# A change to a kernel

A Trainium2 kernel in raw Bass. Each change is traced through the code before it is run; then its result is given, and at the end why.

## The inputs

From the reference program:

~~~python
kernel_name = 'mk_vit_tower_cls_d2_tok_img256_r4_a3536b'
~~~

The reference program's inputs, by name, type and shape:

~~~text
x: float32 [32, 64, 64, 1]
cls_tok: float32 [1, 1, 64]
L0_tok_p_w: float32 [32, 3]
L0_tok_p_b: float32 [32]
L0_tok_fw: float32 [4, 2, 32, 32, 12, 12, 2]
L0_tok_w1_w: float32 [4, 32, 32]
L0_tok_w1_b: float32 [4, 32]
L0_tok_w2_w: float32 [4, 32, 32]
L0_tok_w2_b: float32 [4, 32]
L0_tok_q1_w: float32 [4, 32]
L0_tok_q1_b: float32 [4]
L0_tok_q2_w: float32 [1, 4]
L0_tok_q2_b: float32 [1]
L0_attn_Wq_comp: float32 [64, 64]
L0_attn_Wkv_comp: float32 [64, 64]
L0_attn_Wqc: float32 [64, 48]
L0_attn_Wqr: float32 [64, 16]
L0_attn_Wkc: float32 [64, 48]
L0_attn_Wkr: float32 [64, 16]
L0_attn_Wv: float32 [64, 64]
L0_ffn_attention_mask: float32 [8, 1, 1, 1024]
L0_ffn_wr: float32 [64, 1]
L0_ffn_br: float32 [1]
L0_ffn_w1: float32 [64, 256]
L0_ffn_b1: float32 [256]
L0_ffn_w2: float32 [256, 64]
L0_ffn_b2: float32 [64]
L1_ffn_Wq_pk: float32 [64, 512]
L1_ffn_pk_keys: float32 [2, 64, 8, 32]
L1_ffn_Wq: float32 [64, 512]
L1_ffn_keys_table: float32 [32768, 64]
L1_ffn_values_table: float32 [32768, 64]
L1_ffn_Wo: float32 [512, 64]
~~~

## The kernel

This version passes the check below. Parts that the changes do not touch are left out, as marked.

~~~python
from contextlib import ExitStack
import numpy as np
import concourse.bass as bass
from concourse import mybir
F32 = mybir.dt.float32
U32 = mybir.dt.uint32
BF16 = mybir.dt.bfloat16
ALU = mybir.AluOpType
ACT = mybir.ActivationFunctionType
AX = mybir.AxisListType
B = 32
S = 64
CH = 32
LAYERS = 4
KY = 12
KX = 24
NQ = 4
T = S + 1
PAIRS = B // 2
CHUNKS = 4
PPC = PAIRS // CHUNKS
BPC = B // CHUNKS
OG = CH // 4
YH = 2
KYP = KY // 2
MODES = KYP * KX
N = BPC * S
CONSTS = {}
def _part(name, array):
    CONSTS[name] = np.asarray(array, np.float64)
def _tables():
# ... lines 32 to 64 left out
    _part("eye32", np.tile(np.eye(32), (4, 1)))
# ... lines 66 to 95 left out
COL = {}
# ... lines 97 to 100 left out
CONST_COLS = _at
def const_table():
    t = np.zeros((128, CONST_COLS), np.float32)
    for n, a in CONSTS.items():
        c, r, w = COL[n]
        t[:r, c:c + w] = a
    return t
def grow(ap, axis, n):
    shape = list(ap.shape)
    return ap.unsqueeze(axis).to_broadcast(shape[:axis] + [n] + shape[axis:])
def wait_for(m, eng, sem, value):
    eng.wait_ge(sem, value)
    if not isinstance(value, int):
        eng.sem_inc(m["waits"], 1)
def spectrum_of_input(nc, io, m):
    with ExitStack() as ctx:
        def sb(name, shape):
            return ctx.enter_context(nc.sbuf_tensor(name, shape, F32))
        def sem(name):
            return ctx.enter_context(nc.semaphore(name))
# ... lines 121 to 138 left out
        bank = [ctx.enter_context(nc.psum_tensor(f"prep_bank{i}", [128, 512], F32)) for i in range(2)]
# ... lines 140 to 145 left out
        SMALL = 11
        HEAD_IN, HEAD_W, SHARE, FWD_Y, TURN_X, FWD_X, TURN_K, SPREAD = 0, 1, 2, 10, 14, 15, 17, 19
        with nc.Block() as block:
# ... lines 149 to 169 left out
            def _(pool):
                nc.gpsimd.memset(m["mix1"][:, :, :], 0.0)
                nc.gpsimd.memset(m["inv_in"][:, :, :, :], 0.0)
                nc.gpsimd.memset(m["mix2"][:, :, :], 0.0).then_inc(zeroed, 1)
            @block.tensor
            def _(pe):
# ... lines 176 to 214 left out
                for y in range(KYP):
                    for half in range(2):
                        step = SPREAD + 2 * y + half
                        pe.wait_ge(taken, step - 1)
                        pe.matmul(bank[step % 2][:, 0:384], pick_x[:, y].rearrange("p a o -> p (a o)"),
                                  x0t[:, 12 * half:12 * half + 12, :].rearrange("p k b -> p (k b)"), start=True, stop=False)
                        kk = k + y * KX + 12 * half
                        pe.matmul(bank[step % 2][:, 0:384], pick_c[:, :, :].rearrange("p a o -> p (a o)"),
                                  grow(cst[0:12, kk:kk + 12], 2, B), start=False, stop=True).then_inc(filled, 1)
            @block.vector
            def _(dve):
# ... lines 226 to 270 left out
BLOCKS = 12
BM = MODES // BLOCKS
BN = BM * B
PLAN_MIX, PLAN_TURN = 2 * BLOCKS, 2 * PAIRS
HEADPART = PLAN_MIX + BLOCKS + PLAN_TURN
FULL, SHORT = 48, 32
TAIL = BLOCKS
ITEMS = HEADPART + CHUNKS * FULL + TAIL
ACT_ITEMS = (HEADPART + 1) // 2 + CHUNKS * FULL // 2
DVE_ITEMS = ITEMS - ACT_ITEMS
def by_act(j):
    return j // 2 + 1
def by_dve(j):
    return (j + 1) // 2
def fourier_layers(nc, io, m):
    with ExitStack() as ctx:
        def sb(name, shape):
            return ctx.enter_context(nc.sbuf_tensor(name, shape, F32))
        def sem(name):
            return ctx.enter_context(nc.semaphore(name))
# ... lines 291 to 304 left out
        bank = [ctx.enter_context(nc.psum_tensor(f"bank{i}", [128, 512], F32)) for i in range(8)]
# ... lines 306 to 322 left out
        def C(name, rows=128):
            c, _, w = COL[name]
            return cst[0:rows, c:c + w]
        def bases(l):
            return l * ITEMS, l * ACT_ITEMS + 1, l * DVE_ITEMS + 1
        def chunk_bases(l, ch, size):
            f, a, d = bases(l)
            return f + HEADPART + ch * size, a + by_act(HEADPART - 1) + ch * (size // 2), d + by_dve(HEADPART - 1) + ch * (size // 2)
        def pe_layer(pe, l, last):
            f, a, d = bases(l)
            def taken(j, a=a, d=d):
                wait_for(m, pe, ta, a + by_act(j))
                if j > 0:
                    wait_for(m, pe, td, d + by_dve(j))
            def slot(j, a=a, d=d):
                if j < 4:
                    if j == 0:
                        wait_for(m, pe, ta, a)
                        wait_for(m, pe, td, d)
                elif j % 2 == 0:
                    wait_for(m, pe, ta, a + by_act(j - 4))
                else:
                    wait_for(m, pe, td, d + by_dve(j - 4))
            wait_for(m, pe, signed, l + 1)
# ... lines 347 to 374 left out
            assert j == HEADPART
            size = SHORT if last else FULL
            with pe.Fori(0, CHUNKS) as ch:
                pe_chunk(pe, l, ch, last, size)
# ... lines 379 to 387 left out
        def pe_chunk(pe, l, ch, last, size):
            f, a, d = chunk_bases(l, ch, size)
            n = l * CHUNKS + ch
            def taken(j):
                wait_for(m, pe, ta, a + by_act(j))
                if j > 0:
                    wait_for(m, pe, td, d + by_dve(j))
            def slot(j):
                if j == 0:
                    wait_for(m, pe, ta, a)
                    wait_for(m, pe, td, d)
                elif j >= 4 and j % 2 == 0:
                    wait_for(m, pe, ta, a + by_act(j - 4))
                elif j >= 4:
                    wait_for(m, pe, td, d + by_dve(j - 4))
            def b(j):
                return ring[j % 4]
            j = 0
            for p in range(PPC):
                rhs = inv_in[0:112, bass.ds(ch * PPC + p, 1)].rearrange("p a k o -> p (a k o)")
                for c in range(2):
                    slot(j)
                    pe.matmul(b(j)[:, 0:384], C("inv_x_im" if c else "inv_x_re", 112), rhs).then_inc(full, 1)
                    j += 1
            taken(j - 1)
# ... lines 413 to 420 left out
            def inv_y(k):
                slot(first + k)
                if k % 2 == 0:
                    taken(8 + k // 2)
                pe.matmul(b(first + k)[:, :], C(f"inv_y{k % 2}", 96), zt[:, k // 2]).then_inc(full, 1)
# ... lines 426 to 428 left out
            for k in range(2 * OG):
# ... lines 430 to 437 left out
                if not last:
                    if h == 0 and og >= 2:
                        wait_for(m, pe, ya if og % 2 == 0 else yd, (l * CHUNKS + ch) * 4 + og // 2)
                    ins = pe.matmul(yb[og % 2][0:96, :], C(f"fwd_y{h}"), r[:, k % 4], start=(h == 0), stop=(h == 1))
                    if h == 1:
# ... lines 443 to 456 left out
            for pp in range(2):
                taken(24 + 8 + 4 * pp + 3)
                for c in range(2):
                    slot(j)
                    names = ("fwd_x_cos", "fwd_x_sin") if c == 0 else ("fwd_x_nsin", "fwd_x_cos")
                    for mem in range(2):
                        for src in range(2):
# ... lines 464 to 478 left out
        def take_layer(e, copy, relu, me, l, last):
            done = (ta, td)[me]
            f, a, d = bases(l)
            def item(j, steps, f=f):
                if j % 2 != me:
                    return
                e.wait_ge(full, f + j + 1)
                for s in steps[:-1]:
                    s()
                steps[-1]().then_inc(done, 1)
# ... lines 489 to 503 left out
            for p in range(PAIRS):
                for half in range(2):
# ... lines 506 to 511 left out
                    j += 1
            size = SHORT if last else FULL
            with e.Fori(0, CHUNKS) as ch:
                take_chunk(e, copy, relu, me, l, ch, last, size)
# ... lines 516 to 528 left out
            def b(j):
                return ring[j % 4]
            def item(j, step):
                if j % 2 != me:
                    return
                e.wait_ge(full, f + j + 1)
                step().then_inc(done, 1)
# ... lines 536 to 544 left out
            def take_y(og):
                if last or og % 2 != me:
                    return
                e.wait_ge(y_full, n * OG + og + 1)
                copy(act_y[:, og], yb[og % 2][0:96, :]).then_inc((ya, yd)[me], 1)
# ... lines 550 to 577 left out
        with nc.Block() as block:
            def load(sp, l):
                src = io["mixw"][bass.ds(l, 1)].rearrange("l p m -> p (l m)")
                sp.dma_start(mixw[:, :, :, :].rearrange("p m c o -> p (m c o)"), src).then_inc(weights_in, 16)
            @block.sync
            def _(sp):
                load(sp, 0)
                with sp.Fori(1, LAYERS) as l:
                    sp.wait_ge(full, (l - 1) * ITEMS + PLAN_MIX)
                    load(sp, l)
            @block.gpsimd
            def _(pool):
                with pool.Fori(0, LAYERS) as l:
                    wait_for(m, pool, weights_in, 16 * l + 16)
                    pool.tensor_scalar(mixw[:, :, 0, :], mixw[:, :, 0, :], C("sign")[:, 0:1], None, ALU.mult).then_inc(signed, 1)
            @block.tensor
            def _(pe):
                with pe.Fori(0, LAYERS - 1) as l:
                    pe_layer(pe, l, False)
                pe_layer(pe, LAYERS - 1, True)
            @block.scalar
            def _(act):
                def copy(o, i):
                    return act.activation(o, i, ACT.Copy)
                def relu(o, i):
                    return act.activation(o, i, ACT.Relu)
                act.sem_inc(ta, 1)
                with act.Fori(0, LAYERS - 1) as l:
                    take_layer(act, copy, relu, 0, l, False)
                take_layer(act, copy, relu, 0, LAYERS - 1, True)
            @block.vector
            def _(dve):
                def relu(o, i):
                    return dve.tensor_scalar(o, i, 0.0, None, ALU.max)
                def small_weights(l):
                    at_l = bass.ds(l, 1)
                    dve.wait_ge(dc_in, 2 * l + 1)
                    dve.tensor_copy(w1[:, :], m["mix1"][:, at_l, :].rearrange("p l o -> p (l o)"))
                    dve.tensor_copy(w2[:, :], m["mix2"][:, at_l, :].rearrange("p l o -> p (l o)"))
                    dve.tensor_scalar(dc[:, 0:1], m["dc1"][:, at_l], float(S), None, ALU.mult)
                    dve.tensor_scalar(dc[:, 1:2], m["dc2"][:, at_l], float(S), None, ALU.mult)
                    dve.tensor_tensor(hw[:, :, :], grow(C("eye32"), 1, OG * NQ),
                                      grow(m["head_w"][:, at_l, :].rearrange("p l c -> p (l c)"), 2, 32), ALU.mult).then_inc(ready, 1)
                for start_at_one in (td, dc_in, q_in):
                    dve.sem_inc(start_at_one, 1)
                with dve.Fori(0, LAYERS - 1) as l:
                    small_weights(l)
                    take_layer(dve, dve.tensor_copy, relu, 1, l, False)
                small_weights(LAYERS - 1)
                take_layer(dve, dve.tensor_copy, relu, 1, LAYERS - 1, True)
def tower_head(nc, io, m):
    with ExitStack() as ctx:
        h, qacc = m["h"], m["qacc"]
        wq = ctx.enter_context(nc.sbuf_tensor("head_out_w", [128, 32], F32))
        q2b = ctx.enter_context(nc.sbuf_tensor("q2b", [S, 1], F32))
        bank = [ctx.enter_context(nc.psum_tensor(f"tok{i}", [128, 512], F32)) for i in range(4)]
        loads = ctx.enter_context(nc.semaphore("head_loads"))
        wready = ctx.enter_context(nc.semaphore("head_w_ready"))
        relued = ctx.enter_context(nc.semaphore("head_relued"))
        full = ctx.enter_context(nc.semaphore("tok_filled"))
        taken = ctx.enter_context(nc.semaphore("tok_taken"))
        with nc.Block() as block:
            @block.sync
            def _(sp):
                sp.dma_start(q2b[:, :], io["q2b"].partition_broadcast(S).rearrange("p a b -> p (a b)")).then_inc(loads, 16)
                sp.dma_start(h[S:T, :, :], grow(io["cls"], 1, B)).then_inc(loads, 16)
                sp.wait_ge(loads, 32)
            @block.vector
            def _(dve):
                c = COL["eye32"][0]
                dve.tensor_scalar(wq[:, :], m["const"][:, c:c + 32], m["q2col"][:, 0:1], None, ALU.mult).then_inc(wready, 1)
                for i in range(4):
                    cols = slice(512 * i, 512 * i + 512)
                    dve.tensor_scalar(qacc[:, :, cols], qacc[:, :, cols], 0.0, None, ALU.max).then_inc(relued, 1)
                dve.wait_ge(loads, 32)
                for i in range(4):
                    dve.wait_ge(full, i + 1)
                    dve.tensor_scalar(h[0:S, 8 * i:8 * i + 8, :].rearrange("p b y -> p (b y)"), bank[i][0:S, :], q2b[:, 0:1], None,
                                      ALU.add).then_inc(taken, 1)
            @block.tensor
            def _(pe):
                pe.wait_ge(wready, 1)
                for i in range(4):
                    pe.wait_ge(relued, i + 1)
                    for b in range(8):
                        for yh in range(2):
                            c = 64 * (8 * i + b)
                            ins = pe.matmul(bank[i][0:S, 64 * b + 32 * yh:64 * b + 32 * yh + 32], qacc[:, yh, c:c + 64], wq[:, :])
                    ins.then_inc(full, 1)
TOK = B * T
GB = 7
GROUPS = [(b, min(GB, B - b)) for b in range(0, B, GB)]
NG = len(GROUPS)
VB = 512 // S
EPS = 1e-5
TINY = 1e-24
NEG = -1e30
KK = T // 2 - 1
HID = 256
TOKC = {}
def _token_tables():
# ... lines 679 to 687 left out
    sin[48:] = np.repeat(np.sin(ang), 2, 0) * np.tile([[-1.0], [1.0]], (half, 1))
    TOKC["rope_cos"] = np.tile(cos, (2, 1))
    TOKC["rope_sin"] = np.tile(sin, (2, 1))
_token_tables()
TCOL = {}
# ... lines 693 to 696 left out
TOKC_COLS = _at
def token_table():
    t = np.zeros((128, TOKC_COLS), np.float32)
    for n, a in TOKC.items():
        c, r, w = TCOL[n]
        t[:r, c:c + w] = a
    return t
def tc(m, name, rows=None):
    c, r, w = TCOL[name]
    return m["tok_const"][0:rows or r, c:c + w]
class Chain:
    def __init__(self, eng, sem, base=0, m=None):
        self.eng, self.sem, self.base, self.n, self.m = eng, sem, base, 0, m
    def __call__(self, ins):
        self.n += 1
        ins.then_inc(self.sem, 1)
        self.eng.wait_ge(self.sem, self.base + self.n)
        if self.m:
            self.eng.sem_inc(self.m["waits"], 1)
def norm_sems(ctx, nc, name):
    return {k: ctx.enter_context(nc.semaphore(f"{name}_{k}")) for k in ("input", "squared", "spread", "rooted", "done", "chain")}
def norm_vector(dve, n, k, link, x, y, sq, s, centre=True):
# ... lines 719 to 725 left out
    if centre:
        dve.tensor_scalar(v, v, 1.0 / S, EPS, ALU.mult, ALU.add).then_inc(n["spread"], 1)
    else:
        dve.tensor_scalar(v, v, TINY, None, ALU.max).then_inc(n["spread"], 1)
    dve.wait_ge(n["rooted"], k)
# ... lines 731 to 734 left out
    link(dve.reciprocal(rec, tmp))
    dve.tensor_tensor(y, y if centre else x, grow(rec, 2, S), ALU.mult).then_inc(n["done"], 1)
    dve.wait_ge(n["done"], k)
def norm_scalar(act, n, k, y, sq, s):
    act.wait_ge(n["input"], k)
    act.activation(sq, y, ACT.Square).then_inc(n["squared"], 1)
    act.wait_ge(n["spread"], k)
    act.activation(s[:, 64:96], s[:, 32:64], ACT.Sqrt).then_inc(n["rooted"], 1)
def turn_tokens(pe, ident, x, bank, full, n=0):
    for g, (b0, nb) in enumerate(GROUPS):
        for i in range(nb):
            ins = pe.transpose(bank[g][0:S, T * i:T * i + T], x[:, b0 + i, :], ident[0:T, 0:T])
        ins.then_inc(full, 1)
def take_turned(act, xt, bank, full, taken):
    for g, (b0, nb) in enumerate(GROUPS):
        act.wait_ge(full, g + 1)
        act.activation(xt[:, T * b0:T * (b0 + nb)], bank[g][0:S, 0:T * nb], ACT.Copy).then_inc(taken, 1)
def attend_sems(ctx, nc, name):
    names = ("scores_full", "scores_taken", "maxed", "shifted", "exped", "summed", "inverted", "probs",
             "turned_full", "turned_taken", "out_full", "out_taken")
    return {k: ctx.enter_context(nc.semaphore(f"{name}_{k}")) for k in names}
# ... lines 756 to 794 left out
def attend_scalar(act, a, k, probs, probs_t, bank):
    act.wait_ge(a["shifted"], k + 1)
    act.activation(probs[:, :, :], probs[:, :, :], ACT.Exp).then_inc(a["exped"], 1)
    for g, (b0, nb) in enumerate(GROUPS):
        act.wait_ge(a["turned_full"], NG * k + g + 1)
        act.activation(probs_t[:, b0:b0 + nb, :].rearrange("p b t -> p (b t)"), bank[g][0:T, 0:T * nb], ACT.Copy)\
           .then_inc(a["turned_taken"], 1)
def latent_attention(nc, io, m):
    with ExitStack() as ctx:
        def sb(name, shape):
            return ctx.enter_context(nc.sbuf_tensor("la_" + name, shape, F32))
        def sem(name):
            return ctx.enter_context(nc.semaphore("la_" + name))
# ... lines 808 to 814 left out
        bank = [ctx.enter_context(nc.psum_tensor(f"la_bank{i}", [128, 512], F32)) for i in range(8)]
# ... lines 816 to 822 left out
            def _(sp):
                sp.dma_start(m["tok_const"][:, :], io["tok_const"]).then_inc(loads, 16)
                sp.dma_start(wdown[:, :, :], io["la_down"]).then_inc(loads, 16)
                sp.dma_start(wup[:, :], io["la_up"]).then_inc(loads, 16)
                sp.wait_ge(loads, 48)
# ... lines 828 to 878 left out
            def _(act):
                norm_scalar(act, n, 1, xn[:, :, :], sq[:, :, :], s)
                act.wait_ge(wfull, 1)
                for i, o in enumerate((0, 128, 64, 192)):
                    act.activation(wq[:, o:o + 64], bank[7][0:S, 64 * i:64 * i + 64], ACT.Copy)
                act.activation(wq[:, 256:320], bank[7][0:S, 256:320], ACT.Copy).then_inc(wtaken, 1)
                take_turned(act, xt, bank, tfull, ttaken)
                for g in range(B // VB):
                    act.wait_ge(vfull, g + 1)
                    act.activation(v[:, VB * g:VB * g + VB, :].rearrange("p b d -> p (b d)"), bank[4 + g][0:T, :], ACT.Copy)\
                       .then_inc(vtaken, 1)
                attend_scalar(act, a, 0, probs, probs_t, bank)
def routed_feed_forward(nc, io, m):
    with ExitStack() as ctx:
        def sb(name, shape):
            return ctx.enter_context(nc.sbuf_tensor("ff_" + name, shape, F32))
        def sem(name):
            return ctx.enter_context(nc.semaphore("ff_" + name))
# ... lines 897 to 902 left out
        bank = [ctx.enter_context(nc.psum_tensor(f"ff_bank{i}", [128, 512], F32)) for i in range(8)]
# ... lines 904 to 910 left out
            def _(sp):
                sp.dma_start(wr[:, :], io["ff_wr"]).then_inc(loads, 16)
                sp.dma_start(br[:, :], io["ff_br"].partition_broadcast(T).rearrange("p a b -> p (a b)")).then_inc(loads, 16)
                sp.dma_start(w1[:, :], io["ff_w1"]).then_inc(loads, 16)
                sp.dma_start(b1[:, :], io["ff_b1"]).then_inc(loads, 16)
                sp.dma_start(w2[:, :, :], io["ff_w2"].rearrange("(i p) d -> p i d", i=2)).then_inc(loads, 16)
                sp.dma_start(b2[:, :], io["ff_b2"]).then_inc(loads, 16)
                sp.wait_ge(loads, 96)
# ... lines 919 to 979 left out
                link(dve.tensor_tensor(ties[:, :, :], ties[:, :, :], grow(tc(m, "before"), 1, B), ALU.mult))
# ... lines 981 to 992 left out
KT = (TOK + 127) // 128
CHN = TOK // 5
def similarity_attention(nc, io, m):
    with ExitStack() as ctx:
        def sb(name, shape):
            return ctx.enter_context(nc.sbuf_tensor("sa_" + name, shape, F32))
        def sem(name):
            return ctx.enter_context(nc.semaphore("sa_" + name))
# ... lines 1001 to 1007 left out
        bank = [ctx.enter_context(nc.psum_tensor(f"sa_bank{i}", [128, 512], F32)) for i in range(8)]
# ... lines 1009 to 1012 left out
        REST = TOK - 128 * (KT - 1)
        with nc.Block() as block:
            @block.gpsimd
            def _(pool):
                pool.memset(ft[:, TOK:], 0.0)
                pool.memset(ftok[:, KT - 1, :], 0.0)
                pool.memset(ftok[:, 0:KT - 1, S:T], 1.0).then_inc(zero, 1)
                pool.wait_ge(zero, 1)
                pool.memset(ftok[0:REST, KT - 1, S:T], 1.0).then_inc(zero, 1)
            @block.tensor
            def _(pe):
# ... lines 1024 to 1026 left out
                for t in range(KT):
                    r = REST if t == KT - 1 else 128
                    ins = pe.transpose(bank[t // 8][0:r, S * (t % 8):S * (t % 8) + S], ft[:, 128 * t:128 * t + r], ident[0:S, 0:S])
                    if t % 8 == 7 or t == KT - 1:
# ... lines 1031 to 1033 left out
                with pe.Fori(0, 5) as c:
                    q = ft[:, bass.ds(c * CHN, CHN)]
                    def score(t):
                        if t >= 3:
                            wait_for(m, pe, exped, c * KT + t - 1)
                        elif t == 0:
                            wait_for(m, pe, exped, c * KT + 1)
                        pe.matmul(bank[t % 3][:, 0:CHN], ft[:, 128 * t:128 * t + 128], q).then_inc(sfull, 1)
# ... lines 1042 to 1059 left out
            def _(act):
                norm_scalar(act, n, 1, xn[:, :, :], sq[:, :, :], s)
                norm_scalar(act, n, 2, xn[:, :, :], sq[:, :, :], s)
                take_turned(act, ft, bank, tfull, ttaken)
                act.sem_inc(exped, 1)
                with act.Fori(0, 5) as c:
                    for t in range(KT):
                        act.wait_ge(sfull, c * KT + t + 1)
                        act.activation(e[:, t % 3, :], bank[t % 3][:, 0:CHN], ACT.Exp).then_inc(exped, 1)
                norm_scalar(act, n, 3, sq[:, :, :], m["probs"][:, :, 0:S], s)
            @block.vector
            def _(dve):
                link = Chain(dve, n["chain"])
                norm_vector(dve, n, 1, link, h[:, :, :], xn[:, :, :], sq[:, :, :], s)
                dve.engine_nop().then_inc(n["input"], 1)
                norm_vector(dve, n, 2, link, xn[:, :, :], xn[:, :, :], sq[:, :, :], s, centre=False)
                dve.wait_ge(zero, 2)
                for g in range(3):
                    dve.wait_ge(ffull, g + 1)
                    k = min(8, KT - 8 * g)
                    r = REST if g == 2 else 128
                    dve.tensor_copy(ftok[0:r, 8 * g:8 * g + k, 0:S], bank[g][0:r, 0:S * k].rearrange("p (t d) -> p t d", d=S))\
                       .then_inc(ftaken, 1)
# ... lines 1083 to 1092 left out
                dve.scalar_tensor_tensor(out=sq[:, :, :], in0=xn[:, :, :], scalar=0.8, in1=att[:, :, 0:S],
                                         op0=ALU.mult, op1=ALU.add).then_inc(n["input"], 1)
                norm_vector(dve, n, 3, link, sq[:, :, :], sq[:, :, :], m["probs"][:, :, 0:S], s, centre=False)
                link(dve.tensor_tensor(h[:, :, :], h[:, :, :], sq[:, :, :], ALU.add))
HEADS = 8
KEYS = 64
TOP = 16
GROUPS_K = 2 * HEADS
TILES = B // 2
DENSE = 3
GH = HEADS - DENSE
SUM_PARTS = ((0, 3), (3, GH))
CHUNKS_K = KEYS ** 2 // 128
BATCHES = CHUNKS_K // 4
BIG = 1e4
UNITS = 2 * HEADS
UNIT_BANKS = ((0, 7), (7, 7), (14, 2))
Q_BANKS = ((0, 3), (3, 3), (6, 2))
def memory_attention(nc, io, m):
    with ExitStack() as ctx:
        def sb(name, shape, dt=F32):
            return ctx.enter_context(nc.sbuf_tensor("me_" + name, shape, dt))
        def sem(name):
            return ctx.enter_context(nc.semaphore("me_" + name))
# ... lines 1117 to 1174 left out
        bank = [ctx.enter_context(nc.psum_tensor(f"me_bank{i}", [128, 512], F32)) for i in range(8)]
        SIM = KVB = (0, 1)
        DS, ATT, OUT = (2, 3), (4, 5, 6), 7
        loads, tfull, ttaken, folded, fold_taken = (sem(x) for x in ("loads", "tfull", "ttaken", "folded", "fold_taken"))
        x_ready, sim_full, sim_ready, sim_used = (sem(x) for x in ("x_ready", "sim_full", "sim_ready", "sim_used"))
        w_shifted, w_exped, posted = sem("w_shifted"), sem("w_exped"), sem("rows_posted")
        slot_free, summed = sem("slot_free"), sem("summed")
# ... lines 1182 to 1184 left out
        LOADS = 10
# ... lines 1186 to 1192 left out
        xq_ready, q_full, q_taken = sem("xq_ready"), sem("q_full"), sem("q_taken")
        vo_full, vo_taken, s_full, s_taken = sem("vo_full"), sem("vo_taken"), sem("scores_full"), sem("scores_taken")
        shifted, exped, p_ready, p_turned, p_taken = (sem(x) for x in ("shifted", "exped", "probs", "probs_turned", "probs_taken"))
        out_full, out_added = sem("out_full"), sem("out_added")
# ... lines 1197 to 1199 left out
        CHOICE = 24
        def choose(dve, u, R, part):
            cls = R == B
            G = HEADS if cls else GH
            before = 0 if part == 1 else 3
            link = Chain(dve, chosen_cls, before) if cls else Chain(dve, chosen, (u - 1) * CHOICE + before, m)
            a, b = slice(0, 8), slice(8, TOP)
            if part == 1:
                wait_for(m, dve, sim_ready, u + 1)
                for g in range(GROUPS_K):
                    ins = dve.max(out=vals[0:R, g, a], in_=sim[0:R, g, :])
# ... lines 1211 to 1253 left out
            for i in range(2):
                H = HEADS if i == 0 else G
                marks = hot[0:R, 0:H * TOP, :]
                link(dve.tensor_tensor(marks, grow(halff[0:R, i, 0:H * TOP], 2, TOP), grow(iota, 1, H * TOP), ALU.is_equal))
                if i == 0 and not cls:
                    with nc.allow_low_precision(reason="counts up to TOP are exact"):
                        link(dve.tensor_reduce(ranks[:, :, 0, :], hot[:, GH * TOP:, :].rearrange("p (h k) i -> p h i k", h=DENSE), AX.X, ALU.add))
                marks = hot[0:R, 0:G * TOP, :]
                marks4 = marks.rearrange("p (h k) i -> p h k i", h=G)
                link(dve.tensor_tensor(marks4, marks4, grow(posb[0:R, HEADS * i:HEADS * i + G, :], 2, TOP), ALU.mult))
                link(dve.tensor_reduce(picked[0:R, i, 0:G * TOP], marks, AX.X, ALU.add))
            if not cls:
                for d in range(DENSE):
# ... lines 1267 to 1278 left out
        def post(dve, u, f):
            hs = slice(*SUM_PARTS[f])
            dve.tensor_copy(wts[:, hs, :], best[:, hs, :])
            dve.tensor_copy(rows[:, hs, :], rows_next[:, hs, :]).then_inc(posted, 1)
        def sum_rows(dve, t, f, post_next):
            if f == 0:
                dve.wait_ge(kv_turned, 2 * t)
            for hd in range(*SUM_PARTS[f]):
                dve.wait_ge(gathered[hd], 16 * TOP * (t + 1))
                dve.tensor_tensor(prod, got[:, hd], grow(wts[:, hd, :], 2, 128), ALU.mult).then_inc(slot_free, 1)
                dve.wait_ge(slot_free, GH + GH * t + hd + 1)
                dve.tensor_reduce(kv[:, hd, :], prod.rearrange("p j c -> p c j"), AX.X, ALU.add).then_inc(summed, 1)
                dve.wait_ge(summed, GH * t + hd + 1)
            if post_next:
                post(dve, t + 2, f)
                dve.wait_ge(posted, 2 * t + 2 + f + 1)
        def dense_turn(pe, t):
            wait_for(m, pe, dense_ready, DENSE * t + DENSE)
            for d in range(DENSE):
                o = slice(128 * d, 128 * d + 128)
                pe.transpose(bank[DS[0]][:, o], below[:, d].rearrange("p i k -> p (i k)"), ident[:, :])
                for k in range(TOP):
                    ins = pe.matmul(bank[DS[1]][:, o], places[:, d, :, k], one[:, :], start=(k == 0), stop=(k == TOP - 1))
            ins.then_inc(dense_turned, 1)
        def split_scalar(act, t):
            D = DENSE * 128
            act.wait_ge(dense_turned, t + 2)
            act.activation(split[0][:, :], bank[DS[0]][:, 0:D], ACT.Copy).then_inc(top_part, 1)
            act.activation(steps_t[:, :], bank[DS[1]][:, 0:D], ACT.Copy)
        def split_vector(dve, t):
            dve.wait_ge(top_part, t + 1)
            dve.tensor_tensor(left[:, :], bank[DS[0]][:, 0:DENSE * 128], split[0][:, :], ALU.subtract).then_inc(rest1, 1)
        def split_scalar_low(act, t):
            act.wait_ge(rest1, t + 1)
            act.activation(split[1][:, :], left[:, :], ACT.Copy).then_inc(mid_part, 1)
        def split_vector_low(dve, t):
            dve.wait_ge(mid_part, t + 1)
            dve.tensor_tensor(split[2][:, :], left[:, :], split[1][:, :], ALU.subtract).then_inc(low_part, 1)
            if not isinstance(t, int) or t > 0:
                dve.wait_ge(dense_taken, DENSE * t)
            dve.tensor_copy(inv_z[:, :], total[:, GH:]).then_inc(inv_ready, 1)
            dve.wait_ge(inv_ready, t + 1)
        def dense_tensor(pe, t, d, after_out=False):
            first = (DENSE * t + d) * BATCHES
            tokens = slice(128 * d, 128 * d + 128)
            def marks(b):
                if b >= 2:
                    wait_for(m, pe, penalty_made, first + b - 1)
                for i in range(4):
                    ins = pe.matmul(bank[SIM[b % 2]][:, 128 * i:128 * i + 128], spread[:, 4 * b + i, :], steps_t[:, tokens])
                ins.then_inc(marks_full, 1)
            def scores(b):
                if b >= 2:
                    wait_for(m, pe, wt_made, first + b - 1)
                for i in range(4):
                    for k in range(3):
                        pe.matmul(bank[DS[b % 2]][:, 128 * i:128 * i + 128], spread[:, 4 * b + i, :], split[k][:, tokens],
                                  start=(i == 0 and k == 0), stop=False)
            marks(0)
            if d == 0:
                wait_for(m, pe, low_part, t + 1)
            scores(0)
            for b in range(BATCHES):
                if b + 1 < BATCHES:
                    marks(b + 1)
                wait_for(m, pe, penalty_made, first + b + 1)
                pe.matmul(bank[DS[b % 2]][:, :], minus[:, :], penalty[:, b % 2], start=False, stop=True).then_inc(ds_full, 1)
                if b + 1 < BATCHES:
                    scores(b + 1)
                wait_for(m, pe, wt_made, first + b + 1)
                if b == 0:
                    wait_for(m, pe, dense_taken, DENSE * t + d)
                    if after_out:
                        wait_for(m, pe, out_added, t + 1)
                for i in range(4):
                    ins = pe.matmul(bank[OUT][:, 128 + 128 * d:256 + 128 * d], wt[:, b % 2, 128 * i:128 * i + 128], tab[:, d, 4 * b + i, :],
                                    start=(b == 0 and i == 0), stop=(b == BATCHES - 1 and i == 3))
                ins.then_inc(dense_summed, 1)
        def dense_scalar(act, t, d):
            first = (DENSE * t + d) * BATCHES
            def penal(b):
                act.wait_ge(marks_full, first + b + 1)
                act.activation(penalty[:, b % 2], bank[SIM[b % 2]][:, :], ACT.Relu, bias=threshold[:, 0:1], scale=-BIG).then_inc(penalty_made, 1)
            penal(0)
            for b in range(BATCHES):
                if b + 1 < BATCHES:
                    penal(b + 1)
                act.wait_ge(ds_full, first + b + 1)
                if b >= 2:
                    act.wait_ge(dense_summed, first + b - 1)
                act.activation(wt[:, b % 2], bank[DS[b % 2]][:, :], ACT.Exp).then_inc(wt_made, 1)
            act.wait_ge(dense_summed, first + BATCHES)
            act.wait_ge(inv_ready, t + 1)
            act.activation(kv[:, GH + d, :], bank[OUT][:, 128 + 128 * d:256 + 128 * d], ACT.Copy, scale=inv_z[:, d:d + 1])\
               .then_inc(dense_taken, 1)
        def attend_a(dve, t):
            for g, (u0, nu) in enumerate(UNIT_BANKS):
                dve.wait_ge(s_full, 3 * t + g + 1)
                dve.tensor_tensor(probs[:, u0:u0 + nu, :], bank[ATT[g]][0:T, 0:T * nu].rearrange("p (u t) -> p u t", t=T),
                                  grow(tc(m, "causal"), 1, nu), ALU.add).then_inc(s_taken, 1)
            dve.wait_ge(s_taken, 3 * t + 3)
            dve.tensor_reduce(mx[:, :], probs[:, :, :], AX.X, ALU.max).then_inc(attending, 1)
            dve.wait_ge(attending, 3 * t + 1)
            dve.tensor_tensor(probs[:, :, :], probs[:, :, :], grow(mx[:, :], 2, T), ALU.subtract).then_inc(shifted, 1)
        def attend_b(dve, t):
            dve.wait_ge(exped, t + 1)
            dve.tensor_reduce(z[:, :], probs[:, :, :], AX.X, ALU.add).then_inc(attending, 1)
            dve.wait_ge(attending, 3 * t + 2)
            dve.reciprocal(z[:, :], z[:, :]).then_inc(attending, 1)
            dve.wait_ge(attending, 3 * t + 3)
            dve.tensor_tensor(probs[:, :, :], probs[:, :, :], grow(z[:, :], 2, T), ALU.mult).then_inc(p_ready, 1)
        def attend_c(dve, t):
            dve.wait_ge(out_full, t + 1)
            hb = h[:, bass.ds(2 * t, 2), :]
            dve.tensor_tensor(hb, bank[OUT][0:T, 0:2 * S].rearrange("p (b d) -> p b d", d=S), hb, ALU.add).then_inc(out_added, 1)
        def vector_tile(dve, t, choose_next=True, attend=True):
            split_vector(dve, t)
            if choose_next:
                choose(dve, t + 2, 128, 1)
            split_vector_low(dve, t)
            if attend:
                attend_a(dve, t - 1)
            if choose_next:
                choose(dve, t + 2, 128, 2)
            if attend:
                attend_b(dve, t - 1)
            sum_rows(dve, t, 0, choose_next)
            if attend:
                attend_c(dve, t - 1)
            sum_rows(dve, t, 1, choose_next)
        def similarities(pe, u, R, after_values=False):
            wait_for(m, pe, x_ready, u + 1)
            if after_values:
                wait_for(m, pe, vo_taken, 2 * u - 6)
            else:
                wait_for(m, pe, sim_ready, u)
            pe.matmul(bank[SIM[0]][0:R, :], xtile[:, 0:R], fold[:, 0:512])
            pe.matmul(bank[SIM[1]][0:R, :], xtile[:, 0:R], fold[:, 512:1024]).then_inc(sim_full, 1)
        def unit(g, u0, i):
            return bank[ATT[g]][0:T, T * i:T * i + T], (u0 + i) // 2, (u0 + i) % 2
        def tensor_scores(pe, t):
            wait_for(m, pe, kvt_ready, 2 * t + 2)
            for u in range(UNITS):
                ins = pe.matmul(bank[KVB[u // 8]][0:T, S * (u % 8):S * (u % 8) + S], kvt[S:128, u // 2, u % 2, :], wo[S:128, u // 2, :])
                if u % 8 == 7:
                    ins.then_inc(vo_full, 1)
            wait_for(m, pe, q_taken, 3 * t + 3)
            for g, (u0, nu) in enumerate(UNIT_BANKS):
                for i in range(nu):
                    o, hd, b = unit(g, u0, i)
                    ins = pe.matmul(o, qt[:, hd, T * b:T * b + T], kvt[0:S, hd, b, :])
                ins.then_inc(s_full, 1)
        def tensor_out(pe, t, taken_before):
            wait_for(m, pe, p_ready, t + 1)
            for g, (u0, nu) in enumerate(UNIT_BANKS):
                for i in range(nu):
                    ins = pe.transpose(unit(g, u0, i)[0], probs[:, u0 + i, :], ident[0:T, 0:T])
                ins.then_inc(p_turned, 1)
            wait_for(m, pe, p_taken, 3 * t + 3)
            wait_for(m, pe, vo_taken, 2 * t + 2)
            wait_for(m, pe, dense_taken, taken_before)
            wait_for(m, pe, out_added, t + 1)
            for b in range(2):
                for hd in range(HEADS):
                    ins = pe.matmul(bank[OUT][0:T, S * b:S * b + S], probs_t[:, 2 * hd + b, :], vo[hd // 4][:, S * ((2 * hd + b) % 8):S * ((2 * hd + b) % 8) + S],
                                    start=(hd == 0), stop=(hd == HEADS - 1))
            ins.then_inc(out_full, 1)
        def queries(pe, t):
            wait_for(m, pe, xq_ready, t + 1)
            for g, (h0, nh) in enumerate(Q_BANKS):
                for i in range(nh):
                    ins = pe.matmul(bank[ATT[g]][0:S, 2 * T * i:2 * T * i + 2 * T], wq[:, h0 + i, :], xq[:, :])
                ins.then_inc(q_full, 1)
        def turn_kv(pe, t):
            for f in range(2):
                wait_for(m, pe, summed, GH * t + min(4 * f + 4, GH))
                if f == 1:
                    wait_for(m, pe, dense_taken, DENSE * t + DENSE)
                for i in range(4):
                    ins = pe.transpose(bank[KVB[f]][:, 128 * i:128 * i + 128], kv[:, 4 * f + i, :], ident[:, :])
                ins.then_inc(kv_turned, 1)
        def tensor_tile(pe, t, ahead=True, attend=True, more=True):
            if attend:
                tensor_scores(pe, t - 1)
            if ahead:
                similarities(pe, t + 3, 128, attend)
                wait_for(m, pe, sim_ready, t + 4)
            elif attend:
                wait_for(m, pe, vo_taken, 2 * t)
            dense_tensor(pe, t, 0)
            dense_tensor(pe, t, 1)
            if attend:
                tensor_out(pe, t - 1, DENSE * t + 2)
            queries(pe, t)
            dense_tensor(pe, t, 2, after_out=attend)
            if more:
                dense_turn(pe, t + 1)
            turn_kv(pe, t)
        def copy_x(act, t):
            act.wait_ge(sim_full, t + 1)
            act.activation(xtile[:, :].rearrange("p (b t) -> p b t", b=2),
                           xt[:, bass.ds(2 * T * t, 2 * T)].rearrange("p (b t) -> p b t", b=2)[:, :, 0:S], ACT.Copy)\
               .then_inc(x_ready, 1)
        def copy_xq(act, t):
            act.wait_ge(q_full, 3 * t)
            act.activation(xq[:, :], xt[:, bass.ds(2 * T * t, 2 * T)], ACT.Copy).then_inc(xq_ready, 1)
        def copy_sim(act, u, R):
            act.wait_ge(sim_full, u + 1)
            act.wait_ge(sim_used, u)
            for i in range(2):
                ins = act.activation(sim[0:R, HEADS * i:HEADS * i + HEADS, :].rearrange("p g k -> p (g k)"), bank[SIM[i]][0:R, :], ACT.Copy)
            ins.then_inc(sim_ready, 1)
        def exp_weights(act, u, R):
            act.wait_ge(w_shifted, u + 1)
            act.activation(best[0:R], best[0:R], ACT.Exp).then_inc(w_exped, 1)
        def scalar_tile(act, t, ahead=True, choose_next=True, attend=True):
            if ahead:
                copy_x(act, t + 2)
            copy_xq(act, t)
            split_scalar_low(act, t)
            if attend:
                for i in range(2):
                    act.wait_ge(vo_full, 2 * (t - 1) + i + 1)
                    act.activation(vo[i], bank[KVB[i]][0:T, :], ACT.Copy).then_inc(vo_taken, 1)
            if ahead:
                copy_sim(act, t + 3, 128)
            if attend:
                act.wait_ge(shifted, t)
                act.activation(probs[:, :, :], probs[:, :, :], ACT.Exp).then_inc(exped, 1)
            dense_scalar(act, t, 0)
            if choose_next:
                exp_weights(act, t + 2, 128)
            dense_scalar(act, t, 1)
            if attend:
                for g, (u0, nu) in enumerate(UNIT_BANKS):
                    act.wait_ge(p_turned, 3 * (t - 1) + g + 1)
                    act.activation(probs_t[:, u0:u0 + nu, :].rearrange("p u t -> p (u t)"), bank[ATT[g]][0:T, 0:T * nu], ACT.Copy)\
                       .then_inc(p_taken, 1)
            for g, (h0, nh) in enumerate(Q_BANKS):
                act.wait_ge(q_full, 3 * t + g + 1)
                act.activation(qt[:, h0:h0 + nh, :].rearrange("p h t -> p (h t)"), bank[ATT[g]][0:S, 0:2 * T * nh], ACT.Copy,
                               scale=S ** -0.5).then_inc(q_taken, 1)
            dense_scalar(act, t, 2)
            if choose_next:
                split_scalar(act, t + 1)
            for f in range(2):
                hs = slice(4 * f, 4 * f + 4)
                act.wait_ge(kv_turned, 2 * t + f + 1)
                act.activation(kvt[:, hs, :, 0:S], bank[KVB[f]][:, :].rearrange("p (h b t) -> p h b t", h=4, b=2), ACT.Copy)
                act.activation(kvt[:, hs, :, S], kvt_cls[:, hs, bass.ds(2 * t, 2)], ACT.Copy).then_inc(kvt_ready, 1)
        def gather(pool, t):
            for hd in range(GH):
                if hd in (0, SUM_PARTS[1][0]):
                    wait_for(m, pool, posted, 2 * t + (1 if hd == 0 else 2))
                wait_for(m, pool, slot_free, GH * t + hd + 1)
                for j in range(TOP):
                    pool.indirect_dma_start(got[:, hd, j, :], None, io["table"],
                                            bass.IndirectOffsetOnAxis(rows[:, hd, j:j + 1], 0)).then_inc(gathered[hd], 16)
        with nc.Block() as block:
# ... lines 1538 to 1555 left out
            def _(pool):
                pool.memset(threshold[:, :], BIG * (TOP + 0.5)).then_inc(spread_made, 1)
                wait_for(m, pool, cls_posted, 1)
                for hd in range(HEADS):
                    for j in range(TOP // 4):
                        k = TOP // 4 * hd + j
                        pool.indirect_dma_start(got[:, 3 + k // TOP, k % TOP, :], None, io["table"],
                                                bass.IndirectOffsetOnAxis(rows_cls[:, hd, j:j + 1], 0)).then_inc(cls_gathered, 16)
                pool.wait_ge(folded, GROUPS_K)
                pool.wait_ge(spread_made, 2)
                with pool.Fori(0, TILES) as t:
                    gather(pool, t)
            @block.tensor
            def _(pe):
# ... lines 1570 to 1576 left out
                wait_for(m, pe, ttaken, NG)
                similarities(pe, 0, B)
                similarities(pe, 1, 128)
                similarities(pe, 2, 128)
                wait_for(m, pe, sim_ready, 3)
                wait_for(m, pe, cls_summed, 2)
                for hd in range(HEADS):
# ... lines 1584 to 1587 left out
                dense_turn(pe, 0)
                tensor_tile(pe, 0, attend=False)
                with pe.Fori(1, TILES - 2) as t:
                    tensor_tile(pe, t)
                tensor_tile(pe, TILES - 2, ahead=False)
                tensor_tile(pe, TILES - 1, ahead=False, more=False)
                tensor_scores(pe, TILES - 1)
                tensor_out(pe, TILES - 1, DENSE * TILES)
            @block.scalar
            def _(act):
# ... lines 1598 to 1603 left out
                act.activation(xtile[:, 0:B], xt[:, 0:TOK].rearrange("p (b t) -> p b t", t=T)[:, :, S], ACT.Copy).then_inc(x_ready, 1)
                copy_sim(act, 0, B)
                copy_x(act, 0)
                copy_sim(act, 1, 128)
                act.activation(minus[:, :], ident[:, :], ACT.Copy, scale=-1.0)
                act.activation(one[:, :], ident[:, :], ACT.Copy)
# ... lines 1610 to 1612 left out
                exp_weights(act, 1, 128)
                copy_sim(act, 2, 128)
                act.wait_ge(cls_turned, 1)
                act.activation(kvt_cls[:, :, :].rearrange("p h b -> p (h b)"), bank[KVB[0]][:, 0:B * HEADS], ACT.Copy).then_inc(cls_taken, 1)
                act.wait_ge(cls_taken, 1)
                act.wait_ge(spread_made, 2)
                split_scalar(act, 0)
                scalar_tile(act, 0, attend=False)
                with act.Fori(1, TILES - 2) as t:
                    scalar_tile(act, t)
                scalar_tile(act, TILES - 2, ahead=False)
                scalar_tile(act, TILES - 1, ahead=False, choose_next=False)
                t = TILES - 1
                for i in range(2):
                    act.wait_ge(vo_full, 2 * t + i + 1)
                    act.activation(vo[i], bank[KVB[i]][0:T, :], ACT.Copy).then_inc(vo_taken, 1)
                act.wait_ge(shifted, t + 1)
                act.activation(probs[:, :, :], probs[:, :, :], ACT.Exp).then_inc(exped, 1)
# ... lines 1631 to 1635 left out
            def _(dve):
# ... lines 1637 to 1665 left out
                dve.wait_ge(cls_turned, 1)
                vector_tile(dve, 0, attend=False)
                with dve.Fori(1, TILES - 2) as t:
                    vector_tile(dve, t)
                vector_tile(dve, TILES - 2)
                vector_tile(dve, TILES - 1, choose_next=False)
                attend_a(dve, TILES - 1)
                attend_b(dve, TILES - 1)
                attend_c(dve, TILES - 1)
def program(nc, io, out):
    with ExitStack() as ctx:
        def sb(name, shape):
            return ctx.enter_context(nc.sbuf_tensor(name, shape, F32))
        m = {"h": sb("h", [T, B, S]), "waits": ctx.enter_context(nc.semaphore("waits"))}
        with ExitStack() as tower:
            def tsb(name, shape):
                return tower.enter_context(nc.sbuf_tensor(name, shape, F32))
# ... lines 1683 to 1701 left out
        for name in ("probs", "probs_t"):
            m[name] = release.enter_context(nc.sbuf_tensor(name, [T, B, T], F32))
# ... lines 1704 to 1709 left out
def store(nc, m, out):
    with nc.semaphore("stored") as stored, nc.Block() as block:
        @block.sync
        def _(sp):
            h = m["h"]
            sp.dma_start(out[:, 1:T, :].rearrange("b t d -> t b d"), h[0:S, :, :]).then_inc(stored, 16)
            sp.dma_start(out[:, 0:1, :].rearrange("b t d -> t b d"), h[S:T, :, :]).then_inc(stored, 16)
            sp.wait_ge(stored, 32)
def laid_out(i):
    f = {k: np.asarray(v) for k, v in i.items()}
    ones = np.ones((1, B * S), np.float32)
    grid = np.tile(np.linspace(0.0, 1.0, S).astype(np.float32), B)[None]
# ... lines 1722 to 1733 left out
    a["lift_c"] = np.tile(np.stack([p[:, 1], p[:, 2], pb]), (4, 1))
# ... lines 1735 to 1765 left out
    a["eye32"] = np.tile(np.eye(B, dtype=np.float32), (4, 1))
    return {k: np.ascontiguousarray(v) for k, v in a.items()}
def kernel(**inputs):
    import concourse.bacc as bacc
    from concourse.bass_utils import run_bass_kernel_spmd
    nc = bacc.Bacc("TRN2", target_bir_lowering=False, num_devices=1)
    arrays = laid_out(inputs)
    io = {k: nc.dram_tensor("in_" + k, v.shape, mybir.dt.from_np(v.dtype), kind="ExternalInput").ap() for k, v in arrays.items()}
    out = nc.dram_tensor("out_h", (B, T, S), F32, kind="ExternalOutput").ap()
    program(nc, io, out)
    got = run_bass_kernel_spmd(nc, [{"in_" + k: v for k, v in arrays.items()}], core_ids=[0])
    return got.results[0]["out_h"]
~~~

## The check

Each version is built for the chip and then run in the instruction-level simulator with its race detector on. The run must end, and the outputs must be finite and agree with the reference within bounds. A version can fail by a data race, a semaphore race, a deadlock, NaN or inf, wrong values, a read of memory that it has not written, or a refusal by the build. The simulator fills memory that was never written with NaN and refuses most reads of bytes that still belong to an earlier tile. The race detector takes semaphore waits and drains, with what follows from them, as order. Queue order serves between TensorE's matmuls and transposes, except in the row-tile case below; on another engine it does not order a compute instruction's write after an earlier compute instruction's read, whatever the distance. It also counts as data races, when nothing orders them, two engines on one PSUM bank and 32-partition quadrant, reads included; two matmuls from different row tiles of one tiling mode into one bank and quadrant; and two Pool instructions in which different Q7 cores both read or both write the same 16 partitions, the cores being counted from each operand's start partition. A wait on an engine's compute instruction covers its earlier compute instructions. Most reads of SBUF or PSUM bytes last written under another tensor's name are refused, padding included.

## Change 1, to the kernel above

~~~diff
--- before.py
+++ after.py
@@ -1393,9 +1393,9 @@
             dve.tensor_tensor(hb, bank[OUT][0:T, 0:2 * S].rearrange("p (b d) -> p b d", d=S), hb, ALU.add).then_inc(out_added, 1)
         def vector_tile(dve, t, choose_next=True, attend=True):
             split_vector(dve, t)
+            split_vector_low(dve, t)
             if choose_next:
                 choose(dve, t + 2, 128, 1)
-            split_vector_low(dve, t)
             if attend:
                 attend_a(dve, t - 1)
             if choose_next:
@@ -1406,12 +1406,9 @@
             if attend:
                 attend_c(dve, t - 1)
             sum_rows(dve, t, 1, choose_next)
-        def similarities(pe, u, R, after_values=False):
+        def similarities(pe, u, R):
             wait_for(m, pe, x_ready, u + 1)
-            if after_values:
-                wait_for(m, pe, vo_taken, 2 * u - 6)
-            else:
-                wait_for(m, pe, sim_ready, u)
+            wait_for(m, pe, sim_ready, u)
             pe.matmul(bank[SIM[0]][0:R, :], xtile[:, 0:R], fold[:, 0:512])
             pe.matmul(bank[SIM[1]][0:R, :], xtile[:, 0:R], fold[:, 512:1024]).then_inc(sim_full, 1)
         def unit(g, u0, i):
@@ -1460,12 +1457,11 @@
         def tensor_tile(pe, t, ahead=True, attend=True, more=True):
             if attend:
                 tensor_scores(pe, t - 1)
-            if ahead:
-                similarities(pe, t + 3, 128, attend)
-                wait_for(m, pe, sim_ready, t + 4)
-            elif attend:
                 wait_for(m, pe, vo_taken, 2 * t)
             dense_tensor(pe, t, 0)
+            if ahead:
+                similarities(pe, t + 3, 128)
+                wait_for(m, pe, sim_ready, t + 4)
             dense_tensor(pe, t, 1)
             if attend:
                 tensor_out(pe, t - 1, DENSE * t + 2)
@@ -1500,12 +1496,12 @@
                 for i in range(2):
                     act.wait_ge(vo_full, 2 * (t - 1) + i + 1)
                     act.activation(vo[i], bank[KVB[i]][0:T, :], ACT.Copy).then_inc(vo_taken, 1)
-            if ahead:
-                copy_sim(act, t + 3, 128)
+            dense_scalar(act, t, 0)
             if attend:
                 act.wait_ge(shifted, t)
                 act.activation(probs[:, :, :], probs[:, :, :], ACT.Exp).then_inc(exped, 1)
-            dense_scalar(act, t, 0)
+            if ahead:
+                copy_sim(act, t + 3, 128)
             if choose_next:
                 exp_weights(act, t + 2, 128)
             dense_scalar(act, t, 1)
~~~

### Trace

1. The hunks in order.
   - `vector_tile`: `split_vector_low` moves ahead of `choose(..., 1)`. It touches `left`, `split[1]`, `split[2]`, `total`, `inv_z`, `mid_part`, `dense_taken`, `low_part`, `inv_ready`.
   - `similarities`: the `after_values` branch goes, so the wait is always `sim_ready >= u`. Banks 0 and 1.
   - `tensor_tile`: `wait_for(m, pe, vo_taken, 2 * t)` now belongs to `attend`. `similarities(t + 3)` and the wait `sim_ready >= t + 4` go behind `dense_tensor(pe, t, 0)`.
   - `scalar_tile`: `dense_scalar(t, 0)` comes first, then the Exp of `probs`, then `copy_sim(t + 3)`.

2. Does the Vector move close a cycle? At t=1 `split_vector_low` waits `mid_part >= 2`. `split_scalar_low(1)` gives that after `rest1 >= 2`, from `split_vector(1)` just before. The scalar queue first passes `copy_x(3)`, which waits `sim_full >= 4`, and `copy_xq(1)`, which waits `q_full >= 3`; both come from tensor tile 0. `dense_taken >= 3` also comes from tile 0. No cycle. `total[:, GH:]` was formerly copied after part 1 of the next choice. The writer of `total` inside `choose` is left out, but the copy still precedes part 2 and is only earlier than before.

3. Does the new place of `similarities` stall? At t=1, u=4 waits `x_ready >= 5`. The cls copy gives 1 and `copy_x(3)` gives 5, ahead of `dense_scalar(1, 0)`. `sim_ready >= 4` comes from tile 0. `copy_sim(4)` then waits `sim_full >= 5`, and both queues reach it after dense part 0. Its `sim_used >= 4` increment is in the omitted part of `choose`. That choice's `exp_weights` still follows `copy_sim`, as before. The last `ahead` trip, t=13, has u=16 with the same pattern.

4. Are banks 0 and 1 free for `similarities`? `dense_tensor(t, 0)` waits `penalty_made >= first + b + 1` for every b through BATCHES - 1, so all Relu reads are over. Afterwards `sim_ready >= t + 4` covers `copy_sim` before the `marks(0)` of d=1. Closed by those two waits.

5. For t=1, what orders `marks(0)` of d=0? `tensor_scores(0)` waits `kvt_ready >= 2`. `split_scalar(1)` precedes those scalar increments, so `steps_t` is written. `vo_taken >= 2` covers the reads of banks 0 and 1. A middle trip, t=7, waits `kvt_ready >= 14` and `vo_taken >= 14`; the last, t=15, waits 30 and 30. These trips hold.

6. Tile 0 has `attend=False`. The tensor queue runs `dense_turn(pe, 0)`, then `tensor_tile(pe, 0, attend=False)`. With `attend` false no wait remains at the top. Inside `dense_tensor(0, 0)` the first call is `marks(0)`; `if b >= 2` is false, so its four matmuls into bank 0 start with no wait and read `spread[:, i, :]` and `steps_t[:, 0:128]`. The wait on `low_part >= 1` stands after `marks(0)`.

7. Who writes `steps_t`? `split_scalar(act, 0)` does: `act.activation(steps_t[:, :], bank[DS[1]][:, 0:D], ACT.Copy)`, after `act.wait_ge(dense_turned, 2)`. The last increment needed comes from `dense_turn(0)`, immediately in front of `marks(0)` on the tensor queue. Could an omitted line order it? Lines 1584 to 1587 precede `dense_turn(0)`, so a wait there cannot cover a copy that depends on `dense_turn(0)`; a wait for it would stall. `dense_turn` itself waits only `dense_ready`, before its transposes.

8. How was this ordered before? `similarities(3)` waited `x_ready >= 4`, from `copy_x(2)` in scalar tile 0, after `split_scalar(0)`; then `sim_ready >= 4` also covered the `steps_t` copy. Both waits are now after `dense_tensor(0, 0)`. TensorE write and ScalarE write are on different engines, and the Trainium skill's architecture page says engines synchronise only through semaphores. The read and write of `steps_t` are unordered. The read is likely even to come first, finding bytes not yet written under that name.

9. Bank 0 in tile 0: the scalar read for `kvt_cls` formerly was covered by the same waits. Whether an omitted line has PE wait on `cls_taken` is not shown; this stays a possible second conflict.

10. The scalar hunk: the Exp still waits `shifted >= t`, and `dense_scalar(t, 0)` needs only `inv_ready >= t + 1`, which now comes early from Vector. No stall arises in tile 0 or later.

11. Weighing: the loop trips hold, but the prologue tile loses both waits between the scalar write of `steps_t` and the first `marks(0)`. This order is missing on every schedule. The forecast is a data race on `steps_t`, with a refused or NaN read of the same bytes as the other face of the same fault.

Verdict before the run: it fails with a data race (chance of passing: 4 in 100).

### Result

The version read memory that it had not written, or went out of bounds.

~~~text
RuntimeError: Attempt to read data for sbuf tensor me_steps_t (id: 120) accessed memory that's potentially conflicting with
  - act_t (line 288, 
~~~

## Trying a fix

Steps 6 to 8 found it. The message names me_steps_t (id: 120), whose bytes still belong to act_t (line 288, where the text is cut). A repair must order tile 0's marks(0) after split_scalar(act, 0); x_ready >= 4, from copy_x(2), does so.

~~~diff
--- before.py
+++ after.py
@@ -1459,4 +1459,6 @@
                 tensor_scores(pe, t - 1)
                 wait_for(m, pe, vo_taken, 2 * t)
+            else:
+                wait_for(m, pe, x_ready, t + 4)
             dense_tensor(pe, t, 0)
             if ahead:
~~~

In tile 0 the fourth x_ready increment comes from copy_x(2), behind the steps_t and kvt_cls copies on the scalar queue, so both are covered. It needs sim_full >= 3, given before tile 0, so no cycle forms. Later tiles have kvt_ready and vo_taken. The remaining risk lies in left-out lines: the moved Vector copy of total, or a buffer of the cls row that relied on the former place of similarities. Chance of passing: 85 in 100.

The patched version passed the check.

The run confirms that waiting `x_ready >= 4` ahead of tile 0's `dense_tensor(pe, 0, 0)` removes the refused read; the patched version was not run on a chip. It cures the fault and keeps every moved block. Beyond the order that the fault calls for, it makes tile 0's `marks(0)` wait for `copy_x(act, 2)` as well. That this copy gives the fourth `x_ready` increment rests partly on left-out lines: the printed lines before it show only two increments, and the third is inferred from `similarities(pe, 2, 128)`, which waits `x_ready >= 3`. No run tested the Vector hunk alone.

## Why change 1 failed

The check refuses most reads of SBUF or PSUM bytes last written under another tensor's name, and nothing made the first `marks(0)` wait for the first write of `steps_t`. In the passing kernel `similarities(3)`, with its `x_ready` wait and the `sim_ready` wait behind it, stood in front. On a chip (not run) TensorE could multiply stale bytes: the Trainium skill's architecture page says engines synchronise only through semaphores.

The trace in hindsight. Steps 6 to 8 reached the cause; step 11 chose the wrong kind of failure. It ranked "a data race on `steps_t`" first and called the refused read "the other face", although step 8 had already said the read was likely to come first. What went unchecked was which report that order gives on a first use. `act.wait_ge(dense_turned, t + 2)`, the `split[0]` copy ahead of the `steps_t` copy, and a wait-free `marks(0)` show the read leading. The printed code has no earlier write under that name, so the name rule decides.

Step 8 also says "TensorE write and ScalarE write"; the pair on `steps_t` is a TensorE read and a ScalarE write.

Step 10 says that `dense_scalar(t, 0)` "needs only `inv_ready >= t + 1`"; it also waits `marks_full`, `ds_full` and `dense_summed`, all from TensorE. Those increments come from `dense_tensor(pe, t, 0)`, which now stands ahead of `similarities` as `dense_scalar` stands ahead of `copy_sim`, so the conclusion that nothing stalls is unchanged.

Step 9's second suspicion, `marks(0)` writing bank 0 against the `kvt_cls` copy, is absent from the patched version: that copy precedes `copy_x(act, 2)` on ScalarE, so `x_ready >= 4` covers it. Whether the failing version had it is not settled by the printed lines.

To carry over. When a block carrying waits moves behind another, trace the first tile with its flags off and find which wait covered each earlier access, by another engine, to the buffers and banks that the other block uses, the first write included. If the unordered read clearly runs before that first write, expect the refused read to be reported ahead of the race.
